# Prologue outer products spread over four row groups and four PSUM banks, adjacency loads split per row tile, and the output store moved behind the next loads

A Trainium2 kernel in raw Bass, reviewed for correctness before it was run.

## The reference

~~~python
import numpy as np
import jax
import jax.numpy as jnp
def _softmax(x, axis=-1):
    return jax.nn.softmax(x, axis=axis)
def _gelu(x):
    return jax.nn.gelu(x, approximate=True)
def _silu(x):
    return jax.nn.silu(x)
def _sigmoid(x):
    return jax.nn.sigmoid(x)
def _layernorm(x, axis=-1, eps=1e-05):
    m = jnp.mean(x, axis=axis, keepdims=True)
    v = jnp.var(x, axis=axis, keepdims=True)
    return (x - m) / jnp.sqrt(v + eps)
def _scatter_add(tgt, idx, src, axis=0):
    return tgt.at[idx].add(src)
def _segment_sum(src, seg, n):
    return jax.ops.segment_sum(src, seg, n)
kernel_name = 'mk_adj_resnorm_d1_adj_r2_c9d2d6'
def setup_inputs(seed: int=0):
    np.random.seed(seed)
    _w = jnp.asarray
    def _rec_inputs():
        import jax
        import jax.numpy as jnp
        _gk = jax.random.key(seed)
        x = -0.000929 + 1 * jax.random.normal(jax.random.fold_in(_gk, 1), (8, 2048, 64), jnp.float32)
        _a = jax.random.bernoulli(jax.random.fold_in(_gk, 2), 0.00390625, (8, 2048, 2048))
        _a = jnp.logical_or(_a, jnp.swapaxes(_a, -1, -2))
        _a = jnp.logical_or(_a, jnp.eye(2048, dtype=bool))
        _af = _a.astype(jnp.float32)
        _af = _af * jax.random.uniform(jax.random.fold_in(_gk, 3), (8, 2048, 2048), jnp.float32, 0.05, 1)
        adj = _af
        return (x, adj)
    x, adj = _rec_inputs()
    def _L0_gnn_setup():
        import jax, jax.numpy as jnp
        import numpy as np
        B, N, C, R = (4, 2048, 64, 16)
        EPS = 1e-12
        key = jax.random.key(seed)
        k_x, k_w, k_u = jax.random.split(key, 3)
        x = jax.random.normal(k_x, (B, N, C), dtype=jnp.float32)
        W = jax.random.uniform(k_w, (B, N, N), dtype=jnp.float32)
        U = 0.01 * jax.random.normal(k_u, (N, R), dtype=jnp.float32)
        w_scale = jnp.asarray(1.0, dtype=jnp.float32)
        return {'x': x, 'W': W, 'U': U, 'w_scale': w_scale}
    _L0_gnn_all = _L0_gnn_setup()
    _L0_gnn_in = {k: v for k, v in _L0_gnn_all.items() if k in ('U', 'w_scale')}
    del _L0_gnn_all
    return {'x': x, 'adj': adj, 'L0_gnn_U': _L0_gnn_in['U'], 'L0_gnn_w_scale': _L0_gnn_in['w_scale']}
def reference(x, adj, L0_gnn_U, L0_gnn_w_scale):
    import jax
    import jax.numpy as jnp
    def _L0_gnn_ref(x, W, U, w_scale):
        import jax, jax.numpy as jnp
        import numpy as np
        B, N, C, R = (4, 2048, 64, 16)
        EPS = 1e-12
        Ws = 0.5 * (W + jnp.swapaxes(W, -1, -2))
        A = jax.nn.sigmoid(U @ U.T)
        K = Ws * A[None, :, :]
        deg = jnp.maximum(K.sum(axis=-1), EPS)
        d = jax.lax.rsqrt(deg)
        K = K * d[:, :, None] * d[:, None, :]
        return w_scale * jnp.einsum('bnm,bmc->bnc', K, x)
    x = _layernorm(x + _L0_gnn_ref(x, adj, L0_gnn_U, L0_gnn_w_scale), axis=-1)
    return x
_drawn_inputs = setup_inputs
def setup_inputs(seed=0):
    import zlib
    import numpy as np
    out = dict(_drawn_inputs(seed))
    spreads = {}
    factors = {'L0_gnn_U': 64.0}
    for name, (base, spread) in spreads.items():
        noise = np.random.default_rng([zlib.crc32(name.encode()), seed]).standard_normal(out[name].shape)
        drawn = base * np.exp(spread * noise) if base else spread * noise
        out[name] = jnp.asarray(drawn.astype(out[name].dtype))
    for name, factor in factors.items():
        out[name] = (out[name] * factor).astype(out[name].dtype)
    return out
~~~

## The kernel before

This version passed the check below.

~~~python
import concourse.bass as bass
from concourse import mybir
from contextlib import ExitStack
def graph_conv_norm(nc: bass.Bass, x: bass.AP, adj: bass.AP, U: bass.AP, w_scale: bass.AP, out: bass.AP):
    fp32 = mybir.dt.float32
    ALU = mybir.AluOpType
    ACT = mybir.ActivationFunctionType
    AX = mybir.AxisListType
    B, N, C = x.shape
    R = U.shape[1]
    P = 128
    NT = N // P
    S = 4
    SQ = S * P
    HALF = SQ // 2
    EPS_DEG = 1e-12
    EPS_LN = 1e-5
    STEPS = [(I, J) for I in range(S) for J in range(I, S)]
    NS = len(STEPS)
    ROWS = [(s, r) for s in range(NS) for r in range(S)]
    SUMS = len(ROWS)
    MIRROR_AT = {}
    for s, r in ROWS:
        if r or STEPS[s][0] != STEPS[s][1]:
            MIRROR_AT[s, r] = len(MIRROR_AT)
    MIRRORS = len(MIRROR_AT)
    LAG = 10
    LAG_K = 6
    BEATS = SUMS + LAG + LAG_K
    def at_beat(t, lag):
        return ROWS[t - lag] if 0 <= t - lag < SUMS else None
    A_AT, a_cols = {}, 0
    for s, (I, J) in enumerate(STEPS):
        for r in range(S):
            A_AT[s, r] = a_cols
            a_cols += SQ - r * P if I == J else SQ
    adj_v = adj.rearrange("b (i r p) m -> b i p r m", r=S, p=P)
    x_v = x.rearrange("b (t p) c -> b p t c", p=P)
    out_v = out.rearrange("b (t p) c -> b p t c", p=P)
    U_v = U.rearrange("(t p) r -> p t r", p=P)
    ctx = ExitStack()
    with ctx:
        def sb(name, shape):
            return ctx.enter_context(nc.sbuf_tensor(name, shape, fp32))
        def sem(name):
            return ctx.enter_context(nc.semaphore(name))
        K = sb("K", [P, S, S, S, SQ])
        A = sb("A", [P, a_cols])
        work = sb("work", [P, 2 * NT * C])
        xs = work[:, 0:NT * C].rearrange("p (t c) -> p t c", c=C)
        yT = work[:, 0:NT * C]
        z = work[:, NT * C:2 * NT * C].rearrange("p (t c) -> p t c", c=C)
        UT = work[0:R, 0:N]
        Un = K[:, S - 1, S - 1, 0, 0:NT * R].rearrange("p (t r) -> p t r", r=R)
        ident = sb("ident", [P, P])
        part = sb("part", [P, NT, S + 1])
        deg2 = sb("deg2", [P, NT])
        deg = sb("deg", [P, NT])
        root = sb("root", [P, NT])
        inv = sb("inv", [P, NT])
        nwt = sb("nwt", [P, NT])
        d = sb("d", [P, NT])
        dw = sb("dw", [P, NT])
        wsc = sb("wsc", [P, 1])
        wsh = sb("wsh", [P, 1])
        zsum = sb("zsum", [P, NT])
        nmean = sb("nmean", [P, NT])
        zsq = sb("zsq", [P, NT])
        var = sb("var", [P, NT])
        rstd = sb("rstd", [P, NT])
        acc = ctx.enter_context(nc.psum_tensor("acc", [P, S * HALF], fp32))
        psT = ctx.enter_context(nc.psum_tensor("psT", [P, 2, SQ], fp32))
        psM = ctx.enter_context(nc.psum_tensor("psM", [P, 2, SQ], fp32))
        psY = ctx.enter_context(nc.psum_tensor("psY", [P, NT * C], fp32))
        w_in = [[sem(f"w_in_{I}{J}") for J in range(S)] for I in range(S)]
        u_in = sem("u_in")
        s_in = sem("s_in")
        x_in = sem("x_in")
        r_in = sem("r_in")
        out_done = sem("out_done")
        zeros = sem("zeros")
        ident_ready = sem("ident_ready")
        part_zero = sem("part_zero")
        ut_ready = sem("ut_ready")
        ut_copied = sem("ut_copied")
        uu_ready = sem("uu_ready")
        a_ready = sem("a_ready")
        wt_ready = sem("wt_ready")
        sum_done = sem("sum_done")
        k_up = sem("k_up")
        kt_ready = sem("kt_ready")
        k_low = sem("k_low")
        deg_step = sem("deg_step")
        deg_ready = sem("deg_ready")
        root_ready = sem("root_ready")
        xs_ready = sem("xs_ready")
        dw_ready = sem("dw_ready")
        product_done = sem("product_done")
        yT_ready = sem("yT_ready")
        y_ready = sem("y_ready")
        z_ready = sem("z_ready")
        nmean_ready = sem("nmean_ready")
        centred = sem("centred")
        zsq_ready = sem("zsq_ready")
        var_ready = sem("var_ready")
        std_ready = sem("std_ready")
        ln_step = sem("ln_step")
        rstd_ready = sem("rstd_ready")
        norm_done = sem("norm_done")
        block = ctx.enter_context(nc.Block())
        @block.sync
        def _(sp):
            def load(b, s):
                I, J = STEPS[s]
                for r, c in ((J, I), (I, J))[:1 if I == J else 2]:
                    sp.dma_start(K[:, r, c, :, :], adj_v[b, r, :, :, c * SQ:(c + 1) * SQ]).then_inc(w_in[r][c], 16)
            sp.dma_start(Un, U_v).then_inc(u_in, 16)
            sp.dma_start(wsc[:, :], w_scale.partition_broadcast(P)).then_inc(s_in, 16)
            for s in range(NS - 1):
                load(0, s)
            sp.wait_ge(ut_ready, 1)
            load(0, NS - 1)
            sp.wait_ge(uu_ready, SUMS)
            sp.dma_start(xs, x_v[0]).then_inc(x_in, 16)
            with sp.Fori(1, B) as b:
                for s in range(NS):
                    sp.wait_ge(product_done, (b - 1) * NS + s + 1)
                    load(b, s)
                sp.wait_ge(y_ready, b)
                sp.dma_start(xs, x_v[b]).then_inc(x_in, 16)
        @block.tensor
        def _(pe):
            def outer(s, r):
                I, J = STEPS[s]
                g, i, c0 = s * S + r, I * S + r, r * P if I == J else 0
                if g >= 2:
                    pe.wait_ge(a_ready, g - 1)
                nc.tensor.matmul(psY[:, (g % 2) * SQ:(g % 2) * SQ + SQ - c0], UT[:, i * P:(i + 1) * P],
                                 UT[:, J * SQ + c0:(J + 1) * SQ], start=True, stop=True).then_inc(uu_ready, 1)
            def transpose_w(b, s, r, first):
                I, J = STEPS[s]
                g = s * S + r
                if r == 0:
                    pe.wait_ge(w_in[J][I], 16 * (b + 1))
                if not first or g >= 2:
                    pe.wait_ge(sum_done, b * SUMS + g - 1)
                for c in range(r if I == J else 0, S):
                    last = nc.tensor.transpose(psT[:, g % 2, c * P:(c + 1) * P],
                                               K[:, J, I, c, r * P:(r + 1) * P], ident[:, :])
                last.then_inc(wt_ready, 1)
            def transpose_k(b, s, c, first):
                I, J = STEPS[s]
                if (s, c) not in MIRROR_AT:
                    return
                g = MIRROR_AT[s, c]
                pe.wait_ge(k_up, b * SUMS + s * S + (c if I == J else S))
                if not first or g >= 2:
                    pe.wait_ge(k_low, b * MIRRORS + g - 1)
                for r in range(c if I == J else S):
                    last = nc.tensor.transpose(psM[:, g % 2, r * P:(r + 1) * P],
                                               K[:, I, J, r, c * P:(c + 1) * P], ident[:, :])
                last.then_inc(kt_ready, 1)
            def product(b, s, r):
                I, J = STEPS[s]
                if r == 0:
                    pe.wait_ge(xs_ready, b * S + J + 1)
                for rows, cols in ((I, J), (J, I))[:1 if I == J else 2]:
                    for h in range(2):
                        moving = K[:, rows, cols, r, :].rearrange("p (k h q) -> p k h q", h=2, q=P)[:, :, h, :]
                        into = acc[h * C:(h + 1) * C, cols * HALF:(cols + 1) * HALF]
                        last = nc.tensor.matmul(into.rearrange("p (k q) -> p k q", q=P), xs[:, rows * S + r, :],
                                                moving, start=(s in (0, 2) and rows == 0 and r == 0),
                                                stop=(s == NS - 1 and r == S - 1), skip_group_check=True)
                if r == S - 1:
                    last.then_inc(product_done, 1)
            def transpose_y(b):
                pe.wait_ge(yT_ready, 2 * (b + 1))
                for q in range(NT // 2):
                    last = nc.tensor.transpose(psY[:, q * P:(q + 1) * P], yT[:, q * P:(q + 1) * P], ident[:, :])
                last.then_inc(y_ready, 1)
            pe.wait_ge(u_in, 16)
            pe.wait_ge(ident_ready, 1)
            for t in range(NT):
                into = psY if t < NT // 2 else acc
                t0 = t % (NT // 2) * P
                last = nc.tensor.transpose(into[0:R, t0:t0 + P], Un[:, t, :], ident[:, :])
            last.then_inc(ut_ready, 1)
            pe.wait_ge(ut_copied, 2)
            for t in range(SUMS + LAG_K):
                if row := at_beat(t, 0):
                    outer(*row)
                    transpose_w(0, *row, True)
                if row := at_beat(t, LAG_K):
                    transpose_k(0, *row, True)
            with pe.Fori(1, B) as b:
                for t in range(BEATS):
                    if row := at_beat(t, LAG):
                        transpose_w(b, *row, False)
                    if row := at_beat(t, 0):
                        product(b - 1, *row)
                    if row := at_beat(t, LAG + LAG_K):
                        transpose_k(b, *row, False)
                    if t == SUMS + 1:
                        transpose_y(b - 1)
            for row in ROWS:
                product(B - 1, *row)
            transpose_y(B - 1)
        @block.vector
        def _(dve):
            def sum_row(b, s, r):
                I, J = STEPS[s]
                g, c0 = s * S + r, r * P if I == J else 0
                if r == 0:
                    dve.wait_ge(w_in[I][J], 16 * (b + 1))
                dve.wait_ge(wt_ready, b * SUMS + g + 1)
                row = K[:, I, J, r, c0:SQ]
                nc.vector.tensor_tensor(row, psT[:, g % 2, c0:SQ], row, ALU.add).then_inc(sum_done, 1)
            def times_a(b, s, r, first):
                I, J = STEPS[s]
                g, c0 = s * S + r, r * P if I == J else 0
                dve.wait_ge(sum_done, b * SUMS + g + 1)
                if first:
                    dve.wait_ge(a_ready, g + 1)
                row = K[:, I, J, r, c0:SQ]
                nc.vector.scalar_tensor_tensor(row, row, 1.0, A[:, A_AT[s, r]:A_AT[s, r] + SQ - c0], ALU.mult, ALU.mult,
                                               accum_out=part[:, I * S + r, J:J + 1]).then_inc(k_up, 1)
            def build(b, t, first):
                if row := at_beat(t, 0):
                    sum_row(b, *row)
                if row := at_beat(t, 1):
                    times_a(b, *row, first)
            def rsqrt(square, root_in, to, done, step, at):
                nc.vector.reciprocal(inv[:, :], root_in).then_inc(step, 1)
                dve.wait_ge(step, at + 1)
                nc.vector.tensor_tensor(nwt[:, :], inv[:, :], inv[:, :], ALU.mult).then_inc(step, 1)
                dve.wait_ge(step, at + 2)
                nc.vector.scalar_tensor_tensor(nwt[:, :], nwt[:, :], -0.5, square, ALU.mult, ALU.mult).then_inc(step, 1)
                dve.wait_ge(step, at + 3)
                nc.vector.scalar_tensor_tensor(to, nwt[:, :], 1.5, inv[:, :], ALU.add, ALU.mult).then_inc(done, 1)
            def scale_x(b):
                dve.wait_ge(k_up, (b + 1) * SUMS)
                dve.wait_ge(k_low, (b + 1) * MIRRORS)
                nc.vector.reduce_sum(deg2[:, :], part[:, :, :], AX.X).then_inc(deg_step, 1)
                dve.wait_ge(deg_step, 5 * b + 1)
                nc.vector.tensor_scalar(deg[:, :], deg2[:, :], 0.5, EPS_DEG, ALU.mult, ALU.max).then_inc(deg_ready, 1)
                dve.wait_ge(root_ready, b + 1)
                rsqrt(deg[:, :], root[:, :], d[:, :], deg_step, deg_step, 5 * b + 1)
                dve.wait_ge(deg_step, 5 * b + 5)
                dve.wait_ge(x_in, 16 * (b + 1))
                for I in range(S):
                    rows = xs[:, I * S:(I + 1) * S, :]
                    nc.vector.tensor_tensor(rows, rows, d[:, I * S:(I + 1) * S].unsqueeze(2).to_broadcast([P, S, C]),
                                            ALU.mult).then_inc(xs_ready, 1)
            def scale_y(b):
                nc.vector.tensor_scalar(dw[:, :], d[:, :], wsh[:, 0:1], None, ALU.mult).then_inc(dw_ready, 1)
            def residual(b):
                dve.wait_ge(y_ready, b + 1)
                dve.wait_ge(r_in, 16 * (b + 1))
                dve.wait_ge(dw_ready, b + 1)
                for t in range(NT):
                    last = nc.vector.scalar_tensor_tensor(z[:, t, :], psY[:, t * C:(t + 1) * C], dw[:, t:t + 1],
                                                          z[:, t, :], ALU.mult, ALU.add, accum_out=zsum[:, t:t + 1])
                last.then_inc(z_ready, 1)
                dve.wait_ge(z_ready, b + 1)
                nc.vector.tensor_scalar(nmean[:, :], zsum[:, :], -1.0 / C, None, ALU.mult).then_inc(nmean_ready, 1)
            def deviation(b):
                dve.wait_ge(zsq_ready, b + 1)
                nc.vector.tensor_scalar(var[:, :], zsq[:, :], 1.0 / C, EPS_LN, ALU.mult, ALU.add).then_inc(var_ready, 1)
                dve.wait_ge(std_ready, b + 1)
                rsqrt(var[:, :], zsum[:, :], rstd[:, :], rstd_ready, ln_step, 3 * b)
            nc.vector.memset(part[:, :, S:S + 1], 0.0).then_inc(part_zero, 1)
            dve.wait_ge(s_in, 16)
            nc.vector.tensor_scalar(wsh[:, :], wsc[:, :], 0.5, None, ALU.mult)
            dve.wait_ge(ut_ready, 1)
            for h, src in enumerate((psY, acc)):
                nc.vector.tensor_copy(UT[:, h * N // 2:(h + 1) * N // 2], src[0:R, :]).then_inc(ut_copied, 1)
            for t in range(SUMS + 1):
                build(0, t, True)
            scale_x(0)
            scale_y(0)
            with dve.Fori(1, B) as b:
                for t in range(SUMS + 1):
                    build(b, t, False)
                scale_x(b)
                residual(b - 1)
                scale_y(b)
                deviation(b - 1)
            residual(B - 1)
            deviation(B - 1)
        @block.scalar
        def _(act):
            def sigmoid(s, r):
                I, J = STEPS[s]
                g, n = s * S + r, SQ - r * P if I == J else SQ
                act.wait_ge(uu_ready, g + 1)
                nc.scalar.activation(A[:, A_AT[s, r]:A_AT[s, r] + n], psY[:, (g % 2) * SQ:(g % 2) * SQ + n],
                                     ACT.Sigmoid).then_inc(a_ready, 1)
            def mirror(b, s, c):
                I, J = STEPS[s]
                if (s, c) not in MIRROR_AT:
                    return
                g, n, at = MIRROR_AT[s, c], c * P if I == J else SQ, S if I == J else I
                act.wait_ge(kt_ready, b * MIRRORS + g + 1)
                nc.scalar.activation(K[:, J, I, c, 0:n], psM[:, g % 2, 0:n], ACT.Copy,
                                     accum_out=part[:, J * S + c, at:at + 1]).then_inc(k_low, 1)
            def drain_y(b):
                act.wait_ge(product_done, (b + 1) * NS)
                for h in range(2):
                    nc.scalar.copy(yT[:, h * SQ:(h + 1) * SQ], acc[:, h * SQ:(h + 1) * SQ]).then_inc(yT_ready, 1)
            def squares(b):
                act.wait_ge(centred, b + 1)
                for t in range(NT):
                    last = nc.scalar.activation(psY[:, t * C:(t + 1) * C], z[:, t, :], ACT.Square,
                                                accum_out=zsq[:, t:t + 1])
                last.then_inc(zsq_ready, 1)
            def root_of_deg(b):
                act.wait_ge(deg_ready, b + 1)
                nc.scalar.activation(root[:, :], deg[:, :], ACT.Sqrt).then_inc(root_ready, 1)
            def root_of_var(b):
                act.wait_ge(var_ready, b + 1)
                nc.scalar.activation(zsum[:, :], var[:, :], ACT.Sqrt).then_inc(std_ready, 1)
            act.wait_ge(part_zero, 1)
            for t in range(SUMS + LAG_K):
                if row := at_beat(t, 0):
                    sigmoid(*row)
                if row := at_beat(t, LAG_K):
                    mirror(0, *row)
            root_of_deg(0)
            with act.Fori(1, B) as b:
                for t in range(BEATS):
                    if t == SUMS:
                        drain_y(b - 1)
                    if row := at_beat(t, LAG + LAG_K):
                        mirror(b, *row)
                root_of_deg(b)
                squares(b - 1)
                root_of_var(b - 1)
            drain_y(B - 1)
            squares(B - 1)
            root_of_var(B - 1)
        @block.gpsimd
        def _(pool):
            def normalise(b):
                pool.wait_ge(z_ready, b + 1)
                pool.wait_ge(nmean_ready, b + 1)
                nc.gpsimd.tensor_tensor(z, z, nmean[:, :].unsqueeze(2).to_broadcast([P, NT, C]),
                                        ALU.add).then_inc(centred, 1)
                pool.wait_ge(centred, b + 1)
                pool.wait_ge(zsq_ready, b + 1)
                pool.wait_ge(rstd_ready, b + 1)
                nc.gpsimd.tensor_tensor(z, z, rstd[:, :].unsqueeze(2).to_broadcast([P, NT, C]),
                                        ALU.mult).then_inc(norm_done, 1)
                pool.wait_ge(norm_done, b + 1)
                pool.dma_start(out_v[b], z).then_inc(out_done, 16)
            nc.gpsimd.memset(ident[:, :], 0.0).then_inc(zeros, 1)
            pool.wait_ge(zeros, 1)
            nc.gpsimd.affine_select(out=ident[:, :], in_=ident[:, :], compare_op=ALU.not_equal, fill=1.0, base=0,
                                    pattern=[[-1, P]], channel_multiplier=1).then_inc(ident_ready, 1)
            pool.wait_ge(uu_ready, SUMS)
            pool.dma_start(z, x_v[0]).then_inc(r_in, 16)
            with pool.Fori(1, B) as b:
                normalise(b - 1)
                pool.wait_ge(out_done, 16 * b)
                pool.dma_start(z, x_v[b]).then_inc(r_in, 16)
            normalise(B - 1)
            pool.wait_ge(out_done, 16 * B)
_INS = ["x", "adj", "L0_gnn_U", "L0_gnn_w_scale"]
_OUT = ((8, 2048, 64), "float32")
def kernel(**inputs):
    import numpy as _np
    import concourse.bacc as _bacc
    from concourse import mybir as _mybir
    from concourse.bass_utils import run_bass_kernel_spmd as _run
    nc = _bacc.Bacc("TRN2", target_bir_lowering=False, num_devices=1)
    arrays, args = {}, []
    for name in _INS:
        a = _np.ascontiguousarray(inputs[name])
        arrays[f"in_{name}_dram"] = a
        args.append(nc.dram_tensor(f"in_{name}_dram", a.shape, _mybir.dt.from_np(a.dtype), kind="ExternalInput").ap())
    shape, dtype = _OUT
    args.append(nc.dram_tensor("out_dram", shape, _mybir.dt.from_np(_np.dtype(dtype)), kind="ExternalOutput").ap())
    graph_conv_norm(nc, *args)
    r = _run(nc, [arrays], core_ids=[0])
    return r.results[0]["out_dram"]
~~~

## The change

The change speeds up the first batch and the hand-over between batches. `U` is replicated along the partitions so that the four `U @ U.T` matmuls of a step use different row groups of the array and write four different PSUM banks, issued as one group per step ahead of the rows that need them. Adjacency blocks are loaded one row tile at a time, each with its own semaphore, so a reload can start as soon as the product of that row is done. The output store waits until the next batch's adjacency loads have landed.

~~~diff
--- before.py
+++ after.py
@@ -49,10 +49,11 @@
         work = sb("work", [P, 2 * NT * C])
         xs = work[:, 0:NT * C].rearrange("p (t c) -> p t c", c=C)
         yT = work[:, 0:NT * C]
         z = work[:, NT * C:2 * NT * C].rearrange("p (t c) -> p t c", c=C)
-        UT = work[0:R, 0:N]
-        Un = K[:, S - 1, S - 1, 0, 0:NT * R].rearrange("p (t r) -> p t r", r=R)
+        UT = work[:, 0:N]
+        Un = A[:, a_cols - NT * R:a_cols].rearrange("p (t r) -> p t r", r=R)
+        Us = K[:, S - 1, S - 1, :, :]
         ident = sb("ident", [P, P])
         part = sb("part", [P, NT, S + 1])
         deg2 = sb("deg2", [P, NT])
         deg = sb("deg", [P, NT])
@@ -71,17 +72,19 @@
         acc = ctx.enter_context(nc.psum_tensor("acc", [P, S * HALF], fp32))
         psT = ctx.enter_context(nc.psum_tensor("psT", [P, 2, SQ], fp32))
         psM = ctx.enter_context(nc.psum_tensor("psM", [P, 2, SQ], fp32))
         psY = ctx.enter_context(nc.psum_tensor("psY", [P, NT * C], fp32))
-        w_in = [[sem(f"w_in_{I}{J}") for J in range(S)] for I in range(S)]
+        outer_bank = [psY[:, 0:SQ], psY[:, SQ:2 * SQ], acc[:, 0:SQ], acc[:, SQ:2 * SQ]]
+        w_in = [[[sem(f"w_in_{I}{J}{r}") for r in range(S)] for J in range(S)] for I in range(S)]
         u_in = sem("u_in")
         s_in = sem("s_in")
         x_in = sem("x_in")
         r_in = sem("r_in")
         out_done = sem("out_done")
         zeros = sem("zeros")
         ident_ready = sem("ident_ready")
         part_zero = sem("part_zero")
+        u_spread = sem("u_spread")
         ut_ready = sem("ut_ready")
         ut_copied = sem("ut_copied")
         uu_ready = sem("uu_ready")
         a_ready = sem("a_ready")
@@ -109,40 +112,49 @@
         norm_done = sem("norm_done")
         block = ctx.enter_context(nc.Block())
         @block.sync
         def _(sp):
-            def load(b, s):
-                I, J = STEPS[s]
-                for r, c in ((J, I), (I, J))[:1 if I == J else 2]:
-                    sp.dma_start(K[:, r, c, :, :], adj_v[b, r, :, :, c * SQ:(c + 1) * SQ]).then_inc(w_in[r][c], 16)
+            def load(b, I, J, r):
+                sp.dma_start(K[:, I, J, r, :], adj_v[b, I, :, r, J * SQ:(J + 1) * SQ]).then_inc(w_in[I][J][r], 16)
+            def load_step(b, s, first):
+                I, J = STEPS[s]
+                for r in range(S):
+                    if not first:
+                        sp.wait_ge(product_done, (b - 1) * SUMS + s * S + r + 1)
+                    load(b, J, I, r)
+                if I != J:
+                    for r in range(S):
+                        load(b, I, J, r)
             sp.dma_start(Un, U_v).then_inc(u_in, 16)
             sp.dma_start(wsc[:, :], w_scale.partition_broadcast(P)).then_inc(s_in, 16)
-            for s in range(NS - 1):
-                load(0, s)
-            sp.wait_ge(ut_ready, 1)
-            load(0, NS - 1)
+            for s in range(NS):
+                if s == NS - 1:
+                    sp.wait_ge(ut_ready, 1)
+                load_step(0, s, True)
             sp.wait_ge(uu_ready, SUMS)
             sp.dma_start(xs, x_v[0]).then_inc(x_in, 16)
             with sp.Fori(1, B) as b:
                 for s in range(NS):
-                    sp.wait_ge(product_done, (b - 1) * NS + s + 1)
-                    load(b, s)
+                    load_step(b, s, False)
                 sp.wait_ge(y_ready, b)
                 sp.dma_start(xs, x_v[b]).then_inc(x_in, 16)
         @block.tensor
         def _(pe):
-            def outer(s, r):
-                I, J = STEPS[s]
-                g, i, c0 = s * S + r, I * S + r, r * P if I == J else 0
-                if g >= 2:
-                    pe.wait_ge(a_ready, g - 1)
-                nc.tensor.matmul(psY[:, (g % 2) * SQ:(g % 2) * SQ + SQ - c0], UT[:, i * P:(i + 1) * P],
-                                 UT[:, J * SQ + c0:(J + 1) * SQ], start=True, stop=True).then_inc(uu_ready, 1)
+            def outer(s):
+                I, J = STEPS[s]
+                for r in range(S):
+                    c0 = r * P if I == J else 0
+                    if s:
+                        pe.wait_ge(a_ready, (s - 1) * S + r + 1)
+                    i, group = I * S + r, slice(r * P // S, r * P // S + R)
+                    nc.tensor.matmul(outer_bank[r][:, 0:SQ - c0], UT[group, i * P:(i + 1) * P],
+                                     UT[group, J * SQ + c0:(J + 1) * SQ], start=True, stop=True).then_inc(uu_ready, 1)
             def transpose_w(b, s, r, first):
                 I, J = STEPS[s]
                 g = s * S + r
                 if r == 0:
-                    pe.wait_ge(w_in[J][I], 16 * (b + 1))
+                    for c in range(S):
+                        pe.wait_ge(w_in[J][I][c], 16 * (b + 1))
                 if not first or g >= 2:
                     pe.wait_ge(sum_done, b * SUMS + g - 1)
                 for c in range(r if I == J else 0, S):
                     last = nc.tensor.transpose(psT[:, g % 2, c * P:(c + 1) * P],
@@ -170,27 +182,29 @@
                         into = acc[h * C:(h + 1) * C, cols * HALF:(cols + 1) * HALF]
                         last = nc.tensor.matmul(into.rearrange("p (k q) -> p k q", q=P), xs[:, rows * S + r, :],
                                                 moving, start=(s in (0, 2) and rows == 0 and r == 0),
                                                 stop=(s == NS - 1 and r == S - 1), skip_group_check=True)
-                if r == S - 1:
-                    last.then_inc(product_done, 1)
+                last.then_inc(product_done, 1)
             def transpose_y(b):
                 pe.wait_ge(yT_ready, 2 * (b + 1))
                 for q in range(NT // 2):
                     last = nc.tensor.transpose(psY[:, q * P:(q + 1) * P], yT[:, q * P:(q + 1) * P], ident[:, :])
                 last.then_inc(y_ready, 1)
-            pe.wait_ge(u_in, 16)
+            pe.wait_ge(u_spread, 1)
             pe.wait_ge(ident_ready, 1)
             for t in range(NT):
                 into = psY if t < NT // 2 else acc
                 t0 = t % (NT // 2) * P
-                last = nc.tensor.transpose(into[0:R, t0:t0 + P], Un[:, t, :], ident[:, :])
+                last = nc.tensor.transpose(into[:, t0:t0 + P], Us[:, t // S, t % S * P:(t % S + 1) * P],
+                                           ident[:, :])
             last.then_inc(ut_ready, 1)
             pe.wait_ge(ut_copied, 2)
+            outer(0)
             for t in range(SUMS + LAG_K):
                 if row := at_beat(t, 0):
-                    outer(*row)
                     transpose_w(0, *row, True)
+                if t % S == 1 and t // S + 1 < NS:
+                    outer(t // S + 1)
                 if row := at_beat(t, LAG_K):
                     transpose_k(0, *row, True)
             with pe.Fori(1, B) as b:
                 for t in range(BEATS):
@@ -209,10 +223,9 @@
         def _(dve):
             def sum_row(b, s, r):
                 I, J = STEPS[s]
                 g, c0 = s * S + r, r * P if I == J else 0
-                if r == 0:
-                    dve.wait_ge(w_in[I][J], 16 * (b + 1))
+                dve.wait_ge(w_in[I][J][r], 16 * (b + 1))
                 dve.wait_ge(wt_ready, b * SUMS + g + 1)
                 row = K[:, I, J, r, c0:SQ]
                 nc.vector.tensor_tensor(row, psT[:, g % 2, c0:SQ], row, ALU.add).then_inc(sum_done, 1)
             def times_a(b, s, r, first):
@@ -268,13 +281,16 @@
                 nc.vector.tensor_scalar(var[:, :], zsq[:, :], 1.0 / C, EPS_LN, ALU.mult, ALU.add).then_inc(var_ready, 1)
                 dve.wait_ge(std_ready, b + 1)
                 rsqrt(var[:, :], zsum[:, :], rstd[:, :], rstd_ready, ln_step, 3 * b)
             nc.vector.memset(part[:, :, S:S + 1], 0.0).then_inc(part_zero, 1)
+            dve.wait_ge(u_in, 16)
+            nc.vector.tensor_copy(Us.rearrange("p a (b k r) -> p (a b) k r", b=S, r=R),
+                                  Un.unsqueeze(2).to_broadcast([P, NT, P // R, R])).then_inc(u_spread, 1)
             dve.wait_ge(s_in, 16)
             nc.vector.tensor_scalar(wsh[:, :], wsc[:, :], 0.5, None, ALU.mult)
             dve.wait_ge(ut_ready, 1)
             for h, src in enumerate((psY, acc)):
-                nc.vector.tensor_copy(UT[:, h * N // 2:(h + 1) * N // 2], src[0:R, :]).then_inc(ut_copied, 1)
+                nc.vector.tensor_copy(UT[:, h * N // 2:(h + 1) * N // 2], src[:, :]).then_inc(ut_copied, 1)
             for t in range(SUMS + 1):
                 build(0, t, True)
             scale_x(0)
             scale_y(0)
@@ -292,9 +308,9 @@
             def sigmoid(s, r):
                 I, J = STEPS[s]
                 g, n = s * S + r, SQ - r * P if I == J else SQ
                 act.wait_ge(uu_ready, g + 1)
-                nc.scalar.activation(A[:, A_AT[s, r]:A_AT[s, r] + n], psY[:, (g % 2) * SQ:(g % 2) * SQ + n],
+                nc.scalar.activation(A[:, A_AT[s, r]:A_AT[s, r] + n], outer_bank[r][:, 0:n],
                                      ACT.Sigmoid).then_inc(a_ready, 1)
             def mirror(b, s, c):
                 I, J = STEPS[s]
                 if (s, c) not in MIRROR_AT:
@@ -303,9 +319,9 @@
                 act.wait_ge(kt_ready, b * MIRRORS + g + 1)
                 nc.scalar.activation(K[:, J, I, c, 0:n], psM[:, g % 2, 0:n], ACT.Copy,
                                      accum_out=part[:, J * S + c, at:at + 1]).then_inc(k_low, 1)
             def drain_y(b):
-                act.wait_ge(product_done, (b + 1) * NS)
+                act.wait_ge(product_done, (b + 1) * SUMS)
                 for h in range(2):
                     nc.scalar.copy(yT[:, h * SQ:(h + 1) * SQ], acc[:, h * SQ:(h + 1) * SQ]).then_inc(yT_ready, 1)
             def squares(b):
                 act.wait_ge(centred, b + 1)
@@ -350,20 +366,22 @@
                 pool.wait_ge(rstd_ready, b + 1)
                 nc.gpsimd.tensor_tensor(z, z, rstd[:, :].unsqueeze(2).to_broadcast([P, NT, C]),
                                         ALU.mult).then_inc(norm_done, 1)
                 pool.wait_ge(norm_done, b + 1)
-                pool.dma_start(out_v[b], z).then_inc(out_done, 16)
             nc.gpsimd.memset(ident[:, :], 0.0).then_inc(zeros, 1)
             pool.wait_ge(zeros, 1)
             nc.gpsimd.affine_select(out=ident[:, :], in_=ident[:, :], compare_op=ALU.not_equal, fill=1.0, base=0,
                                     pattern=[[-1, P]], channel_multiplier=1).then_inc(ident_ready, 1)
             pool.wait_ge(uu_ready, SUMS)
             pool.dma_start(z, x_v[0]).then_inc(r_in, 16)
             with pool.Fori(1, B) as b:
                 normalise(b - 1)
+                pool.wait_ge(w_in[S - 1][S - 1][S - 1], 16 * (b + 1))
+                pool.dma_start(out_v[b - 1], z).then_inc(out_done, 16)
                 pool.wait_ge(out_done, 16 * b)
                 pool.dma_start(z, x_v[b]).then_inc(r_in, 16)
             normalise(B - 1)
+            pool.dma_start(out_v[B - 1], z).then_inc(out_done, 16)
             pool.wait_ge(out_done, 16 * B)
 _INS = ["x", "adj", "L0_gnn_U", "L0_gnn_w_scale"]
 _OUT = ((8, 2048, 64), "float32")
 def kernel(**inputs):
~~~

## The check

The check is the build for the chip, then a run in the instruction-level simulator with its race detector on. The run must end, and the outputs must be finite and agree with the reference within bounds. The ways it can end:

A. it passes
B. a data race: two accesses to the same memory (SBUF, PSUM or DRAM) that nothing orders, a PSUM bank conflict among them
C. a semaphore race: a wait that different increments can meet, or an increment or clear that is not ordered with a wait and can change what the wait sees
D. deadlock or hang: instructions wait on each other for ever, whether the build finds the cycle, the simulator stops, or the run times out
E. NaN or inf turns up in an output or on the way
F. wrong values: finite, but they differ from the reference by more than the check allows
G. a read of memory that was never written or still holds another tile's data, or an access out of bounds
H. the build refuses the kernel: no space, an operand or instruction that the hardware rules do not allow, or a check of the builder such as low-precision accumulation
I. the chip stops the program with an error

## The review, before the run

**Order of PE against ACT in batch 0 (least trusted).** `outer(s)` now issues four matmuls at once, each behind `pe.wait_ge(a_ready, (s - 1) * S + r + 1)`. It is issued at beats with `t % S == 1`, before that beat's `transpose_k`. ACT's loop is unchanged: at beat t it runs `sigmoid(ROWS[t])`, then `mirror(ROWS[t - 6])`. The two in-order streams have to be compared.

- t=1, `outer(1)`: needs `a_ready` up to 4. ACT reaches sigmoid 3 with no mirror before it. Safe.
- t=5, `outer(2)`: needs up to 8. Before sigmoid 7, ACT meets only the mirror of row 0, which returns because (0,0) is not in `MIRROR_AT`. Safe.
- t=9, `outer(3)`: needs `a_ready` of 9, 10, 11 and 12.
  - ACT's order is sigmoid 8, mirror row 2, sigmoid 9, mirror row 3, sigmoid 10.
  - The third matmul (r=2) needs 11, so it needs sigmoid 10, which stands behind the mirror of row 3.
  - Row 3 is (0,3) with mirror index 2, so that mirror waits for `kt_ready` ≥ 3.
  - Before `outer(3)`, PE has issued `transpose_k` only for rows 1 (t=7) and 2 (t=8), so `kt_ready` is 2. The third increment comes from `transpose_k` of row 3, which follows `outer(3)` in the same beat.

PE therefore waits on `a_ready` ≥ 11 while ACT waits on `kt_ready` ≥ 3, and each signal lies behind the other's wait. Nothing else increments either semaphore, so timing cannot break the cycle. DVE then starves, and SP and GpSimd wait for `uu_ready` ≥ 40.

The old order was safe. `outer` at beat t waited for `a_ready` ≥ t−1, which is sigmoid t−2, behind mirrors up to row t−9. PE had already transposed up to row t−7. Now `outer(s)` at beat 4s−3 needs sigmoid 4s−1, behind the mirror of row 4s−8, whose transpose is at PE beat 4s−2. Issuing it at beat 4s−1 would remove the cycle.

**Earlier stages, which must pass to get there.**
- `Us`: the rearrange gives [P,16,8,16], matching the broadcast of `Un`. Each 128-column tile holds eight copies of 16, so `UT[32r:32r+16]` is U transposed for every r.
- `Un` at the end of `A`: it is read before `u_spread`. The sigmoids that overwrite it come after `ut_copied`.
- `Us` in `K[3][3]`: the step 9 load waits for `ut_ready`. Safe.
- Banks: `psY`, `acc`, `psT` and `psM` take two each, eight in all. The four row groups write four different banks, and each reuse waits for the sigmoid that read the bank.
- Row group at partition 96 with 16 rows: the Trainium skill's TensorE page lists 0/32/64/96 as tile positions. A builder limit on 96 is the main other risk.

**Loads.** All 64 `w_in` semaphores gain 16 per batch. `transpose_w` waits for all four row tiles of the block, and `sum_row` waits for its own. About 100 semaphores are in use, below the 256 on the core, of which some are reserved.

**Reloads.** `product_done` now counts 40 per batch. Loads wait for `(b - 1) * SUMS + s * S + r + 1`, and `drain_y` waits for `(b + 1) * SUMS`. Among the products, row r of both blocks is read only by product r, and the `(I, J)` loads follow all four waits. Consistent.

**`acc` reuse.** Products wait for `xs_ready`, which follows all `times_a` and hence every sigmoid. The `start` flags still open each bank. Safe.

**Store.** Each `out_done` wait still has its store before it. The wait on `w_in[3][3][3]` depends only on products of b−1, so it adds no cycle.

**Numerics.** The arithmetic is unchanged.

A 3%, B 3%, C 1%, D 81%, E 1%, F 1%, G 1%, H 8%, I 1%.
Forecast: D.

## The result

The version deadlocked.

~~~text
DeadlockException: Deadlock detected!
simulate(): machine quiescent with 27 timeline(s) still parked — deadlock:
  core 0 I-120: parked on SemWait { wait: SyncWait { sync_type: semaphore, id: 175, ant_name: Some("uu_ready"), wait_mode: sem_ge_imm, wait_value: Some(40), wait_reg: None }, receive_overhead_ns: 0 }
  core 0 I-2029: parked on SemWait { wait: SyncWait { sync_type: semaphore, id: 177, ant_name: Some("wt_ready"), wait_mode: sem_ge_imm, wait_value: Some(11), wait_reg: None }, receive_overhead_ns: 7 }
  core 0 I-2031: parked on DeviceAcquire { device: Engine { engine: DVE, component: WAIT_STAGE }, role: OTHER, parts: DeviceParts { mask: 65535, mode: 0 } }
  core 0 I-2661: parked on DeviceAcquire { device: Engine { engine: Activation, component: WAIT_STAGE }, role: OTHER, parts: DeviceParts { mask: 65535, mode: 0 } }
  core 0 I-2661: parked on SemWait { wait: SyncWait { sync_type: semaphore, id: 180, ant_name: Some("kt_ready"), wait_mode: sem_ge_imm, wait_value: Some(3), wait_reg: None }, receive_overhead_ns: 8 }
  core 0 I-2663: parked on DeviceAcquire { device: Engine { engine: Activation, component: WAIT_STAGE }, role: OTHER, parts: DeviceParts { mask: 65535, mode: 0 } }
  core 0 I-2665: parked on DeviceAcquire { device: Engine { engine: Activation, component: WAIT_STAGE }, role: OTHER, parts: DeviceParts { mask: 65535, mode: 0 } }
  core 0 I-2667: parked on DeviceAcquire { device: Engine { engine: Activation, component: WAIT_STAGE }, role: OTHER, parts: DeviceParts { mask: 65535, mode: 0 } }
  core 0 I-2669: parked on DeviceAcquire { device: Engine { engine: Activation, component: WAIT_STAGE }, role: OTHER, parts: DeviceParts { mask: 65535, mode: 0 } }
  core 0 I-2671: parked on DeviceAcquire { device: Engine { engine: Activation, component: WAIT_STAGE }, role: OTHER, parts: DeviceParts { mask: 65535, mode: 0 } }
  core 0 I-2673: parked on DeviceAcquire { device: Engine { engine: Activation, component: WAIT_STAGE }, role: OTHER, parts: DeviceParts { mask: 65535, mode: 0 } }
  core 0 I-2675: parked on DeviceAcquire { device: Engine { engine: Activation, component: WAIT_STAGE }, role: OTHER, parts: DeviceParts { mask: 65535, mode: 0 } }
  core 0 I-2677: parked on DeviceAcquire { device: Engine { engine: Activation, component: ISSUE_QUEUE }, role: OTHER, parts: DeviceParts { mask: 65535, mode: 0 } }
  core 0 I-2677: parked on DeviceAcquire { device: Engine { engine: Activation, component: SEQ }, role: OTHER, parts: DeviceParts { mask: 65535, mode: 0 } }
[cut]
~~~

## The repair

A later version passed the same check. Against the failing version:

~~~diff
--- before.py
+++ after.py
@@ -336,9 +336,12 @@
                 act.wait_ge(var_ready, b + 1)
                 nc.scalar.activation(zsum[:, :], var[:, :], ACT.Sqrt).then_inc(std_ready, 1)
             act.wait_ge(part_zero, 1)
+            for r in range(S):
+                sigmoid(0, r)
             for t in range(SUMS + LAG_K):
-                if row := at_beat(t, 0):
-                    sigmoid(*row)
+                if t % S == 1 and t // S + 1 < NS:
+                    for r in range(S):
+                        sigmoid(t // S + 1, r)
                 if row := at_beat(t, LAG_K):
                     mirror(0, *row)
             root_of_deg(0)
~~~

## Why

The fault is a circular wait in batch 0 between the PE stream and the ACT stream. The PE lines are `if t % S == 1 and t // S + 1 < NS:` with `outer(t // S + 1)`, and in `outer` the wait `pe.wait_ge(a_ready, (s - 1) * S + r + 1)`. ACT kept its old loop, with one `sigmoid(*row)` per beat and then `mirror(0, *row)` for the row six beats earlier.

**PE in code order.** Beat 7 ends with `transpose_k` of row 1 and beat 8 with that of row 2. Row 0 has no entry in `MIRROR_AT`, so `kt_ready` stands at 2. Beat 9 holds, in order, `transpose_w` of row 9, `outer(3)`, and `transpose_k` of row 3. The first of these brings `wt_ready` to 10. In `outer(3)` the four waits ask for `a_ready` of 9, 10, 11 and 12.

**ACT in code order.** Beat 8 is sigmoid 8 and the mirror of row 2. Beat 9 is sigmoid 9 and the mirror of row 3. Beat 10 begins with sigmoid 10. `outer(2)` had already raised `uu_ready` to 12, so sigmoids 8 and 9 run and `a_ready` reaches 10. Row 3 has mirror index 2, so its mirror waits for `kt_ready` of 3.

**The cycle.** The r=2 wait of `outer(3)` needs `a_ready` of 11, which sigmoid 10 gives. Sigmoid 10 stands behind the mirror of row 3 on ACT. That mirror needs the third `kt_ready`, which `transpose_k` of row 3 gives. That transpose stands behind `outer(3)` on PE. Only the sigmoids raise `a_ready` and only `transpose_k` raises `kt_ready`, each in its engine's order.

The tool's list agrees. I-2661 on Activation is parked on `kt_ready` with `wait_value: Some(3)`. The wait on `wt_ready` for 11 is `sum_row` of row 10, whose transpose belongs to PE beat 10. The wait on `uu_ready` for 40 is one of those written `wait_ge(uu_ready, SUMS)`, on SP and GpSimd. With two of the four matmuls of `outer(3)` issued, `uu_ready` would stand at 14.

**The repair.** It changes only ACT's batch-0 loop. The leading `for r in range(S):` with `sigmoid(0, r)` matches `outer(0)` before PE's loop. The sigmoids of step t // S + 1 are then issued under the same condition as `outer`, ahead of that beat's mirror.

`outer(s)` at PE beat 4s−3 needs the sigmoids of step s−1. These now stand at ACT beat 4s−7, behind mirrors up to row 4s−14 only. The transposes for those rows end at PE beat 4s−8, already past. For s=3, sigmoids 8 to 11 run at ACT beat 5, before any mirror.

In the other direction, the sigmoids of step s at ACT beat 4s−3 stand behind mirrors up to row 4s−10. `outer(s)` stands behind the `transpose_k` of the same rows. The two streams therefore take outer products and mirrors in one common order.

The last step issued is s=9 at t=33, so all 40 sigmoids still run. Every line of the hunk belongs to the cure. It removes the cycle and does not merely silence the check.

The row groups, the split loads, the finer `product_done` and the moved store are unchanged in the version that passed, so none of them needed repair to pass.

**Not settled.** The list is cut, and no line printed shows PE's own wait on `a_ready` for 11. That part is counted from the code.

## On a chip

The same instruction streams would hang on a chip, because each wait needs an increment that stands behind the other engine's wait. This rests on the code and on the Trainium skill: the TensorE page says ACT is strict FIFO and that PE pulls only weight loads ahead while matmuls stay in order, and "Debugging Trainium Hangs" names unsatisfiable semaphore waits as a cause of hangs. No chip run is shown.

## The review in hindsight

The review named the fault and chose the right letter. The deciding step was to lay the two in-order streams side by side and go through `outer(1)`, `outer(2)` and `outer(3)` with numbers, without stopping at the first two, which are safe. At t=9 it wrote that "`kt_ready` is 2" and that the third increment "follows `outer(3)` in the same beat". The run's parked wait on `kt_ready` for 3 is exactly that place.

It also compared the old order with the new one by formula, which showed why the old waits on `a_ready` had been harmless.

Its own proposal, "Issuing it at beat 4s−1 would remove the cycle", moves PE where the repair moved ACT. By the same count, `transpose_k` of row 4s−8 would then already stand before `outer(s)`, so the proposal looks sound, but it was not run.

The 8% for H rested mainly on the row group at partition 96. This version reached simulation, and the later version passed with that line unchanged, so that doubt is closed.

## What to carry to other kernels

When work on one engine is regrouped or issued earlier, lay its new order beside the unchanged order of the engine it exchanges semaphores with. For each wait, find the increment that meets it and list what stands before that increment on its own engine. Count several steps in, because here the steps at t=1 and t=5 were safe and the cycle closed only at t=9, once the delayed mirrors had begun. Where two engines trade two kinds of work, issue both kinds in the same relative order on each.
